# A change to a kernel

A Trainium2 kernel in raw Bass. Each change is traced through the code before it is run; then its result is given, and at the end why.

## The inputs

The reference program's inputs, by name, type and shape:

~~~text
L0_attn_a_x: float32 [1, 1024, 256]
L0_attn_a_norm_w: float32 [256]
L0_attn_a_wq: float32 [2048, 256]
L0_attn_a_wk: float32 [2048, 256]
L0_attn_a_wv: float32 [2048, 256]
L0_attn_a_wo: float32 [256, 2048]
L0_attn_a_qA: float32 [16, 256]
L0_attn_a_qB: float32 [2048, 16]
L0_attn_a_kA: float32 [16, 256]
L0_attn_a_kB: float32 [2048, 16]
L0_attn_a_vA: float32 [16, 256]
L0_attn_a_vB: float32 [2048, 16]
L0_attn_a_oA: float32 [16, 2048]
L0_attn_a_oB: float32 [256, 16]
L0_attn_b_Wq: float32 [256, 2048]
L0_attn_b_Wk: float32 [256, 512]
L0_attn_b_Wv: float32 [256, 512]
L0_attn_b_Wo: float32 [2048, 256]
L0_ffn_gate_w: float32 [16, 256]
L0_ffn_w_gate: float32 [16, 176, 256]
L0_ffn_w_up: float32 [16, 176, 256]
L0_ffn_w_down: float32 [16, 256, 176]
L0_ffn_sw_gate: float32 [352, 256]
L0_ffn_sw_up: float32 [352, 256]
L0_ffn_sw_down: float32 [256, 352]
~~~

## The kernel

This version passes the check below. Parts that the changes do not touch are left out, as marked.

~~~python
from contextlib import ExitStack
import numpy as np
import concourse.bass as bass
from concourse import mybir
F32 = mybir.dt.float32
F32R = mybir.dt.float32r
BF16 = mybir.dt.bfloat16
U32 = mybir.dt.uint32
ALU = mybir.AluOpType
ACT = mybir.ActivationFunctionType
AX = mybir.AxisListType
P = 128
T = 1024
NT = T // P
D = 256
NC = D // P
HALF = 512
LN_EPS = 1e-5
RMS_EPS = 1e-6
# ... lines 20 to 29 stand in the diff
DB = 64
CHB = 12
NE = 16
# ... lines 33 to 40 left out
WO_RING = 4
# ... lines 42 to 54 left out
def build(nc, d, out):
    ctx = ExitStack()
    with ctx:
        def sb(name, shape, dt=F32, c=ctx):
            return c.enter_context(nc.sbuf_tensor(name, shape, dt))
        sem = Sems(nc, ctx)
# ... lines 61 to 68 stand in the diff
        norm_w = sb("norm_w", [P, NC])
        stats = sb("stats", [P, NT, 6])
# ... lines 71 to 74 left out
        rope = sb("rope", [P, 2, T])
        ra = sb("ra", [P, 2, HALF])
        rb = sb("rb", [P, 2, HALF])
        own = ExitStack()
# ... lines 79 to 101 left out
            cinv = sb("cinv", [P, NT], c=own)
        ot = sb("ot", [P, 2, HA, HALF])
# ... lines 104 to 121 stand in the diff
            maska = sb("maska", [P, 2, KW], BF16, own)
# ... lines 123 to 131 stand in the diff
        own = ExitStack()
        with own:
            wb = sb("wb", [P, NC, 3 * P], c=own)
# ... lines 135 to 140 stand in the diff
            kh = sb("kh", [P, 2, 2, T], F32R, own)
            wvb_hi = qh[:, 1, 0, :].rearrange("p (c n) -> p c n", c=NC)
            wvb_lo = qh[:, 1, 1, :].rearrange("p (c n) -> p c n", c=NC)
# ... lines 144 to 165 left out
        def after(engine, name, n):
            if not isinstance(n, int) or n > 0:
                engine.wait_ge(sem(name), n)
# ... lines 169 to 187 left out
        def _(sp):
            for n in range(NT // 2):
                sp.dma_start(x[:, 2 * n:2 * n + 2, :],
                             d["x"][2 * n:2 * n + 2].rearrange("t p d -> p t d")).then_inc(sem(f"x_loaded{n}"), 16)
# ... lines 192 to 207 stand in the diff
            def out_proj(s, w, lora):
                if s == "a":
                    sp.wait_ge(sem("a_weff"), HA)
                else:
                    sp.wait_ge(sem("b_rot"), 6 * NG)
                if lora:
                    sp.dma_start(ob[:, :], d["ob"]).then_inc(sem(f"{s}_ob_loaded"), 16)
                for h in range(HA):
                    u = h % WO_RING
# ... lines 217 to 224 stand in the diff
                    if guard:
                        sp.wait_ge(sem(f"{s}_w_hi"), since(s, "w_hi") + j - 1)
                        sp.wait_ge(sem(f"{s}_w_lo"), since(s, "w_lo") + j - 1)
                    sp.dma_start(wf[:, u, :], d["wf"][j]).then_inc(sem(f"{s}_wf_loaded{u}"), 16)
                load(0, 0, False)
                sp.dma_start(wg[:, :, :], d["wg"]).then_inc(sem(f"{s}_consts"), 16)
                load(1, 1, False)
                sp.wait_ge(sem(f"{before}_oacc"), 2 * HA)
                sp.dma_start(iota[:, :, :], d["iota"]).then_inc(sem(f"{s}_iota"), 16)
# ... lines 234 to 239 left out
            sp.dma_start(wvb[:, :, :], d["wvb"]).then_inc(sem("b_wv_loaded"), 16)
            sp.dma_start(wb[:, :, :], d["wb"][0]).then_inc(sem("wb_loaded"), 16)
            sp.dma_start(rope[:, :, :], d["rope_b"]).then_inc(sem("b_consts"), 16)
            sp.dma_start(maskb[:, :], d["maskb"]).then_inc(sem("b_consts"), 16)
            def load_group(g):
                sp.wait_ge(sem("b_w_hi"), g)
                sp.wait_ge(sem("b_w_lo"), g)
                sp.dma_start(wb[:, :, :], d["wb"][g]).then_inc(sem("wb_loaded"), 16)
            def swap(n, r):
                sp.wait_ge(sem("b_raw"), n + 1)
                for src, dst in ((32, 0), (0, 32), (96, 64), (64, 96)):
                    sp.dma_start(rb[dst:dst + 32, r, :], raw[src:src + 32, r, :]).then_inc(
# ... lines 252 to 264 left out
            for n in range(NT // 2):
                sp.wait_ge(sem("g_added"), since("g", "added") + n + 1)
                sp.dma_start(out[2 * n:2 * n + 2].rearrange("t p d -> p t d"),
                             x[:, 2 * n:2 * n + 2, :]).then_inc(sem("stored"), 16)
            sp.wait_ge(sem("stored"), 16 * (NT // 2))
# ... lines 270 to 281 stand in the diff
                for t in range(4 * half, 4 * half + 4):
                    dve.wait_ge(me, since(s, "ln") + 4 * half + t + 1)
# ... lines 284 to 293 left out
            def normalized(s, half):
                dve.wait_ge(sem(f"{s}_rstd"), since(s, "rstd") + half + 1)
                for t in range(4 * half, 4 * half + 4):
                    v.tensor_scalar(z[:, t, :], x[:, t, :], mv[:, t, 0:1],
                                    rstd[:, 1 if s == "a" else 0, t:t + 1],
                                    ALU.subtract, ALU.mult).then_inc(sem(f"{s}_z"), 1)
# ... lines 300 to 305 left out
                for half in range(2):
                    normalized("a", half)
# ... lines 308 to 314 stand in the diff
                                                     scalar=norm_w[:, q % 2:q % 2 + 1], in1=hi,
                                                     op0=ALU.mult, op1=ALU.subtract)
# ... lines 317 to 319 left out
            def residual(s, half):
                if s in ("f", "g"):
                    dve.wait_ge(sem(f"{s}_down"), since(s, "down") + (HALF_0_DONE, 2 * NJ)[half])
                else:
                    dve.wait_ge(sem(f"{s}_oacc"), HA * (half + 1))
# ... lines 325 to 333 left out
            def add_norm(h):
                if h == 0:
                    dve.wait_ge(sem("a_zt"), 4)
                for t in (2 * h, 2 * h + 1):
                    v.tensor_scalar(z[:, t, :], x[:, t, :], mv[:, t, 0:1], rstd[:, 0, t:t + 1],
                                    ALU.subtract, ALU.mult).then_inc(sem("a_zz"), 1)
# ... lines 340 to 342 left out
            def rope_piece(bank, r, half, swaps):
                at = slice(HALF * half, HALF * half + HALF)
                v.tensor_tensor(ra[:, r, :], ps[:, bank, :], rope[:, 0, at], ALU.mult)
                for src, dst, n in swaps:
                    last = v.tensor_tensor(rb[dst:dst + n, r, :], ps[src:src + n, bank, :],
                                           rope[src:src + n, 1, at], ALU.mult)
                return last
            first_norm()
# ... lines 351 to 363 stand in the diff
                last.then_inc(sem("a_weff"), 1)
            def rope_a(h, piece):
# ... lines 366 to 369 left out
            def row_max(h, u, n):
                dve.wait_ge(sem("a_scores"), 4 * h + n + 1)
                after(dve, "a_exp", 4 * h + n - 3)
                bank = 2 + (n + 2 * u) % 4
                v.tensor_reduce(nmax[:, 2 * n:2 * n + 2], ps[:, bank, 0:2 * KW].rearrange("p (t k) -> p t k", t=2),
                                AX.X, ALU.max, negate=True).then_inc(sem("a_max"), 1)
            def row_inv(h, n):
                dve.wait_ge(sem("a_exp"), 4 * h + n + 1)
# ... lines 378 to 386 stand in the diff
                    elif kind == "max":
                        row_max(h, (u + dh) % 2, n)
                    elif kind == "inv":
# ... lines 390 to 401 stand in the diff
                                       in1=wo[:, h % WO_RING, :], op0=ALU.mult,
                                       op1=ALU.add).then_inc(sem("a_woe"), 1)
            def out_weight_lo(s, h):
                dve.wait_ge(sem(f"{s}_wo_hi"), h + 1)
                v.tensor_tensor(wos[:, h, 1, :], woe[:, h % 2, :] if s == "a" else wo[:, h % WO_RING, :],
                                wos[:, h, 0, :].bitcast(F32), ALU.subtract).then_inc(sem(f"{s}_wo_lo"), 1)
            def out_lo(s, half, h):
                n = HA * half + h
                dve.wait_ge(sem(f"{s}_ot_hi"), n + 1)
                v.tensor_tensor(ot_lo[:, n % OT_RING, :], ot[:, half, h, :], ot_hi[:, n % OT_RING, :].bitcast(F32),
                                ALU.subtract).then_inc(sem(f"{s}_ot_lo"), 1)
# ... lines 413 to 423 stand in the diff
                        residual(s, 0)
                    elif h == 3:
                        mean_square(nxt, s, 0)
# ... lines 427 to 430 left out
                    elif h == 9:
                        dve.wait_ge(sem(f"{nxt}_wg_hi"), since(nxt, "wg_hi") + 1)
                        v.tensor_tensor(wg_lo[:, :, :], wg[:, :, :], wg_hi[:, :, :].bitcast(F32),
                                        ALU.subtract).then_inc(sem(f"{nxt}_wg_lo"), 1)
                    elif h == 10:
# ... lines 436 to 443 stand in the diff
                                ALU.subtract).then_inc(sem(f"{s}_w_lo"), 1)
            out_proj("a", "f")
            def ffn(s, before):
# ... lines 447 to 453 left out
                def w_lo(j, slot, u):
                    ffn_weight_lo(s, j, slot, u)
# ... lines 456 to 460 left out
                def route_top(half):
# ... lines 462 to 466 left out
                    v.tensor_tensor(ex[:, four, :], lg[:, four, :], top[:, four, 0:1].broadcast_to([P, 4, NE]),
                                    ALU.subtract).then_inc(sem(f"{s}_shifted"), 1)
# ... lines 469 to 490 left out
                def step(k, half, b, routed, between=None):
                    dve.wait_ge(sem(f"{s}_silu"), since(s, "silu") + k + 1)
                    if routed:
                        v.tensor_tensor(sg[:, b, :], sg[:, b, :], cwu[:, HALF * half:HALF * half + HALF],
                                        ALU.mult).then_inc(sem(f"{s}_sgc"), 1)
                        dve.wait_ge(sem(f"{s}_sgc"), since(s, "sgc") + k + 1 - HEAD_STEPS)
                    dve.wait_ge(sem(f"{s}_u"), since(s, "u") + k + 1)
                    if not isinstance(k, int) or k >= 2:
                        dve.wait_ge(sem(f"{s}_h_hi"), since(s, "h_hi") + k - 1)
                    v.tensor_tensor(hf[:, b, :], ps[:, 2 + b, :], sg[:, b, :], ALU.mult).then_inc(sem(f"{s}_h"), 1)
                    if between is not None:
                        between()
                    dve.wait_ge(sem(f"{s}_h_hi"), since(s, "h_hi") + k + 1)
                    if not isinstance(k, int) or k >= 2:
                        dve.wait_ge(sem(f"{s}_down"), since(s, "down") + k - 1)
                    v.tensor_tensor(h_lo[:, b, :], hf[:, b, :], h_hi[:, b, :].bitcast(F32),
                                    ALU.subtract).then_inc(sem(f"{s}_h_lo"), 1)
# ... lines 508 to 513 left out
                step(0, 0, 0, False, lambda: logits_out(0))
                route_top(0)
# ... lines 516 to 522 stand in the diff
                route_top(1)
                step(4, 1, 0, False)
# ... lines 525 to 529 left out
                v.tensor_copy(cwu[:, HALF:T], ps[:, 2, :]).then_inc(sem(f"{s}_c_1"), 1)
# ... lines 531 to 594 left out
            def pt_lo_b(h, s):
                c = CHB * h + s
                first, n = chunk_columns(s)
# ... lines 598 to 650 left out
        def _(pool):
            g_ = nc.gpsimd
# ... lines 653 to 659 left out
            norm("a", 0)
# ... lines 661 to 669 stand in the diff
                if piece == 0:
                    after(pool, "a_scores", 4 * h - 4)
                at = HALF * (piece % 2)
                dst = qr[:, u, at:at + HALF] if piece < 2 else kr[:, u, PAD + at:PAD + at + HALF]
                g_.tensor_tensor(dst, ra[:, piece % 2, :], rb[:, piece % 2, :], ALU.add).then_inc(sem("a_rot"), 1)
# ... lines 675 to 681 stand in the diff
                for kind, dh, n in steps_a(("w_lo", "rotate", "norm"), i, u):
                    h = 2 * i + u + dh
                    if kind == "w_lo":
# ... lines 685 to 692 left out
            def w_lo_b(g):
                pool.wait_ge(sem("b_w_hi"), g + 1)
                after(pool, "b_proj", 6 * g)
                g_.tensor_tensor(wb_lo[:, :, :], wb[:, :, :], wb_hi[:, :, :].bitcast(F32),
                                 ALU.subtract).then_inc(sem("b_w_lo"), 1)
            def rot_b(n, piece, r=None):
                half = piece % 2
                r = half if r is None else r
                pool.wait_ge(sem(f"b_swapped{r}"), 64 * (n // 2 + 1) if isinstance(n, int) else 32 * n + 64 - 32 * half)
# ... lines 702 to 745 left out
        def _(act):
# ... lines 747 to 753 stand in the diff
                                            scale=norm_w[:, q % 2:q % 2 + 1])
                    else:
                        ins = s_.copy(xt_hi[:, q % 2, at], ps[:, bank + q % 2, :])
                    ins.then_inc(sem(f"{s}_xt_hi"), 1)
# ... lines 758 to 775 stand in the diff
                after(act, "a_inv", 4 * h + n - 3)
# ... lines 777 to 791 stand in the diff
                n = HA * half + h
                act.wait_ge(sem(f"{s}_ot"), OT_READY[s] * (h + 1))
                after(act, f"{s}_oacc", n - OT_RING + 1)
                s_.copy(ot_hi[:, n % OT_RING, :], ot[:, half, h, :]).then_inc(sem(f"{s}_ot_hi"), 1)
            def out_weight_hi(s, h):
                if s == "a":
                    act.wait_ge(sem("a_woe"), h + 1)
                    s_.copy(wos[:, h, 0, :], woe[:, h % 2, :]).then_inc(sem("a_wo_hi"), 1)
                else:
# ... lines 801 to 824 stand in the diff
                out_hi(s, 1, 1)
                for h in range(HA):
                    if h + 2 < HA:
                        out_hi(s, 1, h + 2)
                    if h == 6:
                        act.wait_ge(sem(f"{nxt}_consts"), since(nxt, "consts") + 16)
                        s_.copy(wg_hi[:, :, :], wg[:, :, :]).then_inc(sem(f"{nxt}_wg_hi"), 1)
                    elif h == 7:
                        ffn_weight_hi(nxt, 0, 0, 0)
                    elif h == 11:
# ... lines 835 to 840 stand in the diff
                    act.wait_ge(sem(f"{s}_down"), since(s, "down") + 2 * j - 5)
                elif j >= RING:
                    act.wait_ge(sem(f"{s}_down"), since(s, "down") + LAST_STEP[j - RING] + 1)
                s_.copy(wf_hi[:, slot, :], wf[:, u, :]).then_inc(sem(f"{s}_w_hi"), 1)
            out_proj("a", "f")
            def w_hi_b(g):
                act.wait_ge(sem("wb_loaded"), 16 * (g + 1))
                after(act, "b_proj", 6 * g)
                s_.copy(wb_hi[:, :, :], wb[:, :, :]).then_inc(sem("b_w_hi"), 1)
            def ffn(s, before):
# ... lines 851 to 854 left out
                def w_hi(j, slot, u):
                    return lambda: ffn_weight_hi(s, j, slot, u)
                def step(k, b, between=None):
                    act.wait_ge(sem(f"{s}_g"), since(s, "g") + k + 1)
                    if not isinstance(k, int) or k >= 2:
                        act.wait_ge(sem(f"{s}_h"), since(s, "h") + k - 1)
                    s_.activation(sg[:, b, :], ps[:, b, :], ACT.Silu).then_inc(sem(f"{s}_silu"), 1)
                    if between is not None:
                        between()
                    act.wait_ge(sem(f"{s}_h"), since(s, "h") + k + 1)
                    if not isinstance(k, int) or k >= 2:
                        act.wait_ge(sem(f"{s}_down"), since(s, "down") + k - 1)
                    s_.copy(h_hi[:, b, :], hf[:, b, :]).then_inc(sem(f"{s}_h_hi"), 1)
# ... lines 868 to 874 stand in the diff
                act.wait_ge(sem(f"{s}_shifted"), since(s, "shifted") + 2)
                s_.activation(ex[:, :, :], ex[:, :, :], ACT.Exp).then_inc(sem(f"{s}_ex"), 1)
# ... lines 877 to 879 left out
                s_.copy(cwu[:, 0:HALF], ps[:, 0, :]).then_inc(sem(f"{s}_c_0"), 1)
# ... lines 881 to 885 left out
                for k, j, half in TAIL:
                    n = SPLIT_IN_TAIL.get(k)
                    step(k, k % 2, None if n is None else w_hi(n, n % RING, n % 2))
                    if s == "f":
                        if k == HALF_0_DONE - 2:
                            act.wait_ge(sem("b_wv_loaded"), 16)
                            s_.copy(wvb_hi[:, :, :], wvb[:, :, :]).then_inc(sem("b_wv_hi"), 1)
# ... lines 893 to 925 left out
            def pt_hi_b(h, s):
                c = CHB * h + s
                first, n = chunk_columns(s)
# ... lines 929 to 937 left out
                for kind, dh, i in steps(("exp", "pt_hi", "o_low", "raw", "high"), g, hh):
# ... lines 939 to 997 left out
        def _(pe):
            t_ = nc.tensor
            def mm(o, l, r, start=True, stop=True):
                return t_.matmul(o, l, r, start=start, stop=stop)
            def norm(s, half, bank):
                for q in range(2 * half, 2 * half + 2):
                    for m in range(4):
                        t = 4 * (q // 2) + m
                        pe.wait_ge(sem(f"{s}_z"), since(s, "z") + t + 1)
                        last = t_.transpose(ps[:, bank + q % 2, P * m:P * m + P], z[:, t, P * (q % 2):P * (q % 2) + P],
                                            idf[:, :])
                    last.then_inc(sem(f"{s}_zt"), 1)
            def three(o, lhs, rhs, first=True, last=True):
                terms = [(lhs(c, a), rhs(c, b)) for c in range(NC) for a, b in ((0, 0), (0, 1), (1, 0))]
                for n, (l, r) in enumerate(terms):
# ... lines 1013 to 1032 stand in the diff
                    pe.wait_ge(sem("a_w_lo"), h + 1)
                if piece >= 2:
                    pe.wait_ge(sem("a_mul"), 4 * h + piece - 1)
# ... lines 1036 to 1042 stand in the diff
                      lambda c, a: (wqk_hi, wqk_lo)[a][:, u, c, w, :],
                      lambda c, b: xt(b, c, at, HALF)).then_inc(sem("a_qk"), 1)
            def values(i, piece):
                if piece == 0:
                    pe.wait_ge(sem("a_w_lo"), 2 * i + 2)
# ... lines 1048 to 1058 stand in the diff
                if n == 0:
                    pe.wait_ge(sem("a_rot"), 4 * h + 4)
# ... lines 1061 to 1064 left out
                bank = 2 + (n + 2 * u) % 4
                for m in range(2):
# ... lines 1067 to 1069 left out
                    last = mm(o, idb[:, :], maska[:, 0 if t == 0 else 1, :], False, True)
                last.then_inc(sem("a_scores"), 1)
# ... lines 1072 to 1099 stand in the diff
                    h = 2 * i + u + dh
                    if kind == "lora":
# ... lines 1102 to 1115 left out
            def out_proj(s, nxt):
                def step(half, h):
                    n = HA * half + h
                    if half == 0:
                        pe.wait_ge(sem(f"{s}_wo_lo"), h + 1)
                    pe.wait_ge(sem(f"{s}_ot_lo"), n + 1)
                    for m in range(4):
                        o = ps[:, ACC[s][half] + m // 2, D * (m % 2):D * (m % 2) + D]
                        for k, (a, w) in enumerate(((0, 0), (0, 1), (1, 0))):
                            ins = t_.matmul(o, (ot_hi, ot_lo)[a][:, n % OT_RING, P * m:P * m + P], wos[:, h, w, :],
                                            start=h == 0 and k == 0 and m % 2 == 0, stop=h == HA - 1 and k == 2,
# ... lines 1127 to 1135 stand in the diff
                    step(1, h)
# ... lines 1137 to 1139 left out
            def ffn(s, before):
                def logits_low(half):
                    pe.wait_ge(sem(f"{s}_xt_lo"), since(s, "xt_lo") + 2 * half + 2)
                    if half == 0:
                        pe.wait_ge(sem(f"{s}_wg_lo"), since(s, "wg_lo") + 1)
                    three(ps[0:NE, ACC[s][half], :], lambda c, a: (wg_hi, wg_lo)[a][:, c, :],
                          lambda c, b: xt(b, c, HALF * half, HALF)).then_inc(sem(f"{s}_logits_t"), 1)
                def logits_turned(half):
                    pe.wait_ge(sem(f"{s}_lgs"), since(s, "lgs") + half + 1)
                    for t in range(4 * half, 4 * half + 4):
                        last = t_.transpose(ps[:, ACC[s][half] + 1, NE * (t % 4):NE * (t % 4) + NE],
                                            lgs[:, P * t:P * t + P], idf[0:NE, 0:NE])
                    last.then_inc(sem(f"{s}_logits"), 1)
                def up(k, j, slot, half, b):
                    pe.wait_ge(sem(f"{s}_w_lo"), since(s, "w_lo") + j + 1)
# ... lines 1155 to 1157 left out
                    three(ps[:, b, :], lambda c, a: (wf_hi, wf_lo)[a][:, slot, P * c:P * c + P],
                          lambda c, p: xt(p, c, at, HALF)).then_inc(sem(f"{s}_g"), 1)
# ... lines 1160 to 1163 left out
                def down(k, slot, half, b, first=False, last=False):
                    pe.wait_ge(sem(f"{s}_h_lo"), since(s, "h_lo") + k + 1)
                    for m in range(4):
                        o = ps[:, ACC[s][half] + m // 2, D * (m % 2):D * (m % 2) + D]
                        for n, (a, w) in enumerate(((0, 0), (0, 1), (1, 0))):
                            ins = t_.matmul(o, (h_hi, h_lo)[a][:, b, P * m:P * m + P],
                                            (wf_hi, wf_lo)[w][:, slot, 2 * D:3 * D],
                                            start=first and n == 0 and m % 2 == 0, stop=last and n == 2,
                                            skip_group_check=True)
# ... lines 1173 to 1188 left out
                for t in range(NT):
                    last = t_.transpose(ps[:, 2 * (t // 4), P * (t % 4):P * (t % 4) + P],
# ... lines 1191 to 1238 left out
            def scores(h, g, kp, hh, i):
# ... lines 1240 to 1244 left out
                bank = 2 * (i % 2)
# ... lines 1246 to 1253 left out
            def turn(h, par, s):
# ... lines 1255 to 1260 left out
                first, n = chunk_columns(s)
                base = 4 if s < 8 else 0
                for m in range(first, first + n):
                    last = t_.transpose(ps[:, 4 + s % 2, P * m:P * m + P],
                                        pb(par, base + m)[:, P * block:P * block + P], idf[:, :])
                last.then_inc(sem("b_turned"), 1)
            def products(h, g, gp, hh, s):
                c = CHB * h + s
                first, n = chunk_columns(s)
                bank = 6 if s < 8 else 7
# ... lines 1271 to 1344 left out
    for kind in kinds:
        piece = kind in PIECES
# ... lines 1347 to 1358 left out
DUE_A = {
    "scores": [-2814, -2697, 374, 3456],
    "max": [-5526, -2751, -703, 2846],
    "exp": [-3466, -584, -433, 2074],
    "inv": [-3918, -2077, 933, 3313],
# ... lines 1364 to 1380 stand in the diff
    found = []
    for kind in kinds:
        for n, due in enumerate(DUE_A[kind]):
            if kind in PAIRED:
                behind, at = divmod(due - 10000 * u, 20000)
                if at >= 10000:
                    continue
                exists = not isinstance(i, int) or 0 <= i - behind < HA // 2
            else:
                behind, at = divmod(due, 10000)
                exists = not isinstance(i, int) or 0 <= 2 * i + u - behind < HA
# ... lines 1392 to 1397 stand in the diff
def pieces_before(g, hh):
    done = sum(due < 10000 * hh + DUE["products"][8] for due in DUE["proj"])
    return 6 * g + 6 + (0 if isinstance(g, int) and g == NG - 1 else done)
def chunk_columns(slot):
    first = max(0, slot - 4) if slot < 8 else slot - 8
# ... lines 1403 to 1406 left out
ACC = {"a": (6, 4), "f": (6, 4), "b": (4, 6), "g": (4, 6)}
# ... lines 1408 to 1427 left out
def loads(n, u, each):
    return (each // 2) * n + each - (each // 2) * u
def rope_table(half, copies, scale, by_source):
    inv = (1.0 / 10000.0 ** (np.arange(half, dtype=np.float32) / half)).astype(np.float32)
# ... lines 1432 to 1437 left out
def kernel(**inputs):
# ... lines 1439 to 1446 left out
    m["idf"] = np.eye(P, dtype=f)
    m["idb"] = np.eye(P, dtype=f).astype(bf16)
# ... lines 1449 to 1462 stand in the diff
    seen = (k > q) & (k <= q + WIN)
# ... lines 1464 to 1491 left out
~~~

## The check

Each version is built for the chip and then run in the instruction-level simulator with its race detector on. The run must end, and the outputs must be finite and agree with the reference within bounds. A version can fail by a data race, a semaphore race, a deadlock, NaN or inf, wrong values, a read of memory that it has not written, or a refusal by the build. The simulator fills memory that was never written with NaN and refuses most reads of bytes that still belong to an earlier tile.

## Change 1, to the kernel above

~~~diff
--- before.py
+++ after.py
@@ -20,10 +20,11 @@
 HA = 16
 WIN = 64
 PAD = WIN
-TP = PAD + T + PAD
-NV = TP // P
 KW = WIN + P
 RANK = 16
+LR = 3 * RANK
+LO = 64
+OR = 80
 LORA_SCALE = 1.0 / RANK
 NG = 8
 QPG = 4
@@ -61,8 +62,8 @@
         ps = ctx.enter_context(nc.psum_tensor("ps", [P, 8, HALF], F32))
         x = sb("x_res", [P, NT, D])
         z = sb("z", [P, NT, D])
-        xt_hi = sb("xt_hi", [P, NC, TP], F32R)
-        xt_lo = sb("xt_lo", [P, NC, TP], F32R)
+        xt_hi = sb("xt_hi", [P, NC, T], F32R)
+        xt_lo = sb("xt_lo", [P, NC, T], F32R)
         yt = sb("yt", [P, 2 * NC, HALF])
         idf = sb("idf", [P, P])
         idb = sb("idb", [P, P], BF16)
@@ -104,18 +105,21 @@
         own = ExitStack()
         with own:
             wa = sb("wa", [P, 2, NC, 3, P], c=own)
-            lb = sb("lb", [3 * RANK, 2, 3 * P], c=own)
-            la = sb("la", [3 * RANK, NC, P], c=own)
-            wef = sb("wef", [P, 2, NC, 3, P], c=own)
+            lb = sb("lb", [P, 2, 3 * P], c=own)
+            lb_hi = sb("lb_hi", [P, 2, 3 * P], F32R, own)
+            lb_lo = sb("lb_lo", [P, 2, 3 * P], F32R, own)
+            la = sb("la", [P, NC, P], c=own)
+            las = sb("las", [P, NC, P], F32R, own)
+            wef = sb("wef", [P, NC, 3, P], c=own)
             wqk_hi = sb("wqk_hi", [P, 2, NC, 2, P], F32R, own)
             wqk_lo = sb("wqk_lo", [P, 2, NC, 2, P], F32R, own)
             wv_hi = sb("wv_hi", [P, NC, 2, P], F32R, own)
             wv_lo = sb("wv_lo", [P, NC, 2, P], F32R, own)
             qr = sb("qr", [P, 2, T], c=own)
             kr = sb("kr", [P, 2, PAD + T], c=own)
-            va = sb("va", [P, 2, NV, 2, P], c=own)
+            va = sb("va", [P, 2, NT, 2, P], c=own)
             pa = sb("pa", [P, NT, 2 * P], c=own)
-            pta = sb("pta", [P, 2, HALF], c=own)
+            pta = sb("pta", [P, 2, NT * KW], c=own)
             nmax = sb("nmax", [P, NT], c=own)
             rsum = sb("rsum", [P, NT], c=own)
             rinv = sb("rinv", [P, NT], c=own)
@@ -123,9 +127,10 @@
         own = ExitStack()
         with own:
             wo = sb("wo", [P, WO_RING, D], c=own)
-            oa = sb("oa", [RANK, WO_RING, P], c=own)
-            ob = sb("ob", [RANK, D], c=own)
+            ob = sb("ob", [OR, D], c=own)
+            ob_s = sb("ob_s", [OR, D], F32R, own)
             woe = sb("woe", [P, 2, D], c=own)
+            oa_s = sb("oa_s", [OR, HA, P], F32R, own)
             ot_hi = sb("ot_hi", [P, OT_RING, HALF], F32R, own)
             ot_lo = sb("ot_lo", [P, OT_RING, HALF], F32R, own)
             wos = sb("wos", [P, HA, 2, D], F32R, own)
@@ -135,6 +140,7 @@
             wb_hi = sb("wb_hi", [P, NC, 3 * P], F32R, own)
             wb_lo = sb("wb_lo", [P, NC, 3 * P], F32R, own)
             wvb = yt[:, 0:NC, :]
+            oa = yt[0:OR, :, :].rearrange("p a n -> p (a n)").rearrange("p (h d) -> p h d", h=HA)
             vb = ot[:, 0, :, :].rearrange("p (g k) (t d) -> p g k t d", k=2, d=DB)[:, :, 1, :, :]
             raw = sb("raw", [P, 2, HALF], c=own)
             qh = sb("qh", [P, 2, 2, T], F32R, own)
@@ -192,16 +198,17 @@
             sp.dma_start(idf[:, :], d["idf"]).then_inc(sem("ident_loaded"), 16)
             sp.dma_start(idb[:, :], d["idb"]).then_inc(sem("ident_loaded"), 16)
             sp.dma_start(norm_w[:, :], d["norm_w"]).then_inc(sem("ident_loaded"), 16)
-            sp.dma_start(la[:, :, :], d["la"]).then_inc(sem("a_consts"), 16)
+            sp.dma_start(la[:, :, :], d["la"]).then_inc(sem("a_la_loaded"), 16)
             sp.dma_start(maska[:, :, :], d["maska"]).then_inc(sem("a_consts"), 16)
             sp.dma_start(rope[:, :, :], d["rope_a"]).then_inc(sem("a_consts"), 16)
             def load_head(h, u, guard):
                 if guard:
                     sp.wait_ge(sem("a_weff"), h - 1)
+                sp.dma_start(lb[:, u, :], d["lb"][h]).then_inc(sem(f"lb_loaded{u}"), 16)
                 sp.dma_start(wa[:, u, :, :, :], d["wa"][h]).then_inc(sem(f"wa_loaded{u}"), 16)
-                sp.dma_start(lb[:, u, :], d["lb"][h]).then_inc(sem(f"wa_loaded{u}"), 16)
             load_head(0, 0, False)
             load_head(1, 1, False)
+            sp.dma_start(oa, d["oa"]).then_inc(sem("oa_loaded"), 16)
             with sp.Fori(1, HA // 2) as i:
                 for u in range(2):
                     load_head(2 * i + u, u, True)
@@ -217,8 +224,6 @@
                     if h >= WO_RING:
                         sp.wait_ge(sem(f"{s}_woe" if lora else f"{s}_wo_lo"), h - WO_RING + 1)
                     sp.dma_start(wo[:, u, :], d[w][h]).then_inc(sem(f"{s}_wo_loaded{u}"), 16)
-                    if lora:
-                        sp.dma_start(oa[:, u, :], d["oa"][h]).then_inc(sem(f"{s}_wo_loaded{u}"), 16)
             def ffn(s, before):
                 sp.wait_ge(sem(f"{before}_oacc"), HA)
                 def load(j, u, guard):
@@ -270,12 +275,8 @@
         @block.vector
         def _(dve):
             v = nc.vector
-            v.memset(xt_hi[:, :, 0:PAD].bitcast(F32), 0.0)
-            v.memset(xt_hi[:, :, PAD + T:TP].bitcast(F32), 0.0)
-            v.memset(xt_lo[:, :, 0:PAD].bitcast(F32), 0.0)
-            v.memset(xt_lo[:, :, PAD + T:TP].bitcast(F32), 0.0)
             v.memset(kr[:, :, 0:PAD], 0.0)
-            v.memset(pa[:, :, KW:2 * P], 0.0)
+            v.memset(pa[:, :, 0:WIN], 0.0)
             v.memset(negh[:, :, :], -0.5).then_inc(sem("padded"), 1)
             def variance(s, half):
                 me = sem(f"{s}_ln")
@@ -308,7 +309,7 @@
             def norm_lo(s, half, bank):
                 for q in range(2 * half, 2 * half + 2):
                     dve.wait_ge(sem(f"{s}_xt_hi"), since(s, "xt_hi") + q + 1)
-                    at = slice(PAD + HALF * (q // 2), PAD + HALF * (q // 2) + HALF)
+                    at = slice(HALF * (q // 2), HALF * (q // 2) + HALF)
                     hi = xt_hi[:, q % 2, at].bitcast(F32)
                     if s == "a":
                         ins = v.scalar_tensor_tensor(out=xt_lo[:, q % 2, at], in0=ps[:, bank + q % 2, :],
@@ -351,13 +352,17 @@
             dve.wait_ge(sem("ident_loaded"), 48)
             norm_lo("a", 0, 0)
             norm_lo("a", 1, 2)
+            def low_rank_lo(h, u):
+                dve.wait_ge(sem("a_lb_hi"), h + 1)
+                v.tensor_tensor(lb_lo[0:LO, u, :], lb[0:LO, u, :], lb_hi[0:LO, u, :].bitcast(F32),
+                                ALU.subtract).then_inc(sem("a_lb_lo"), 1)
             def weff(h, u):
                 dve.wait_ge(sem("a_lora"), h + 1)
-                dve.wait_ge(sem(f"wa_loaded{u}"), loads(h, u, 32))
-                after(dve, "a_w_hi", h - 1)
-                after(dve, "a_w_lo", h - 1)
+                dve.wait_ge(sem(f"wa_loaded{u}"), loads(h, u, 16))
+                after(dve, "a_w_hi", h)
+                after(dve, "a_w_lo", h)
                 for c in range(NC):
-                    last = v.scalar_tensor_tensor(out=wef[:, u, c, :, :].rearrange("p m d -> p (m d)"),
+                    last = v.scalar_tensor_tensor(out=wef[:, c, :, :].rearrange("p m d -> p (m d)"),
                                                   in0=ps[:, c, 0:3 * P], scalar=LORA_SCALE,
                                                   in1=wa[:, u, c, :, :].rearrange("p m d -> p (m d)"),
                                                   op0=ALU.mult, op1=ALU.add)
@@ -378,9 +383,17 @@
                 after(dve, "a_pn", 4 * h + n - 3)
                 v.reciprocal(rinv[:, 2 * n:2 * n + 2], rsum[:, 2 * n:2 * n + 2]).then_inc(sem("a_inv"), 1)
             def head_a(i, ip, u):
-                for kind, dh, n in steps_a(("weff", "rope", "max", "inv"), i, u):
+                if isinstance(i, int) and 2 * i + u == HA - 1:
+                    dve.wait_ge(sem("a_oa_hi"), 1)
+                    v.tensor_tensor(oa_s[LO:OR, :, :], oa[LO:OR, :, :], oa_s[LO:OR, :, :].bitcast(F32),
+                                    ALU.subtract).then_inc(sem("a_oa_lo"), 1)
+                    v.tensor_tensor(ob_s[32:LO, :], ob[32:LO, :], ob_s[32:LO, :].bitcast(F32),
+                                    ALU.subtract).then_inc(sem("a_oa_lo"), 1)
+                for kind, dh, n in steps_a(("lb_lo", "weff", "rope", "max", "inv"), i, u):
                     h = 2 * i + u + dh
-                    if kind == "weff":
+                    if kind == "lb_lo":
+                        low_rank_lo(h, (u + dh) % 2)
+                    elif kind == "weff":
                         weff(h, (u + dh) % 2)
                     elif kind == "rope":
                         rope_a(h, n)
@@ -390,12 +403,15 @@
                         row_inv(h, n)
                 if isinstance(i, int) and 0 <= 2 * i + u < 4:
                     add_norm(2 * i + u)
-            dve.wait_ge(sem("a_consts"), 48)
+            dve.wait_ge(sem("a_la_hi"), 1)
+            v.tensor_tensor(las[LO:P, :, :], la[LO:P, :, :], las[LO:P, :, :].bitcast(F32),
+                            ALU.subtract).then_inc(sem("a_la_lo"), 1)
+            dve.wait_ge(sem("a_consts"), 32)
             all_pairs(dve, head_a)
             dve.wait_ge(sem("a_xz"), NT)
             def low_rank_added(h):
                 dve.wait_ge(sem("a_ol"), h + 1)
-                dve.wait_ge(sem(f"a_wo_loaded{h % WO_RING}"), 32 * (h // WO_RING + 1))
+                dve.wait_ge(sem(f"a_wo_loaded{h % WO_RING}"), 16 * (h // WO_RING + 1))
                 after(dve, "a_wo_hi", h - 1)
                 after(dve, "a_wo_lo", h - 1)
                 v.scalar_tensor_tensor(out=woe[:, h % 2, :], in0=ps[:, h % 2, 0:D], scalar=LORA_SCALE,
@@ -413,11 +429,12 @@
             def out_proj(s, nxt):
                 if s == "a":
                     low_rank_added(0)
+                    low_rank_added(1)
                 for h in range(HA):
-                    if s == "a" and h + 1 < HA:
-                        low_rank_added(h + 1)
                     out_weight_lo(s, h)
                     out_lo(s, 0, h)
+                    if s == "a" and h + 2 < HA:
+                        low_rank_added(h + 2)
                 for h in range(HA):
                     out_lo(s, 1, h)
                     if h == 1:
@@ -436,8 +453,10 @@
                         ffn_weight_lo(nxt, 0, 0, 0)
                     elif h == 12:
                         norm_lo(nxt, 0, 0)
-                    elif h == 14:
+                    elif h == 13:
                         ffn_weight_lo(nxt, 1, 1, 1)
+                    elif h == 15:
+                        ffn_weight_lo(nxt, 2, 2, 0)
             def ffn_weight_lo(s, j, slot, u):
                 dve.wait_ge(sem(f"{s}_w_hi"), since(s, "w_hi") + j + 1)
                 v.tensor_tensor(wf_lo[:, slot, :], wf[:, u, :], wf_hi[:, slot, :].bitcast(F32),
@@ -516,7 +535,6 @@
                 norm_lo(s, 1, ACC[before][1])
                 step(1, 0, 1, False)
                 route_chosen(0)
-                w_lo(2, 2, 0)
                 step(2, 0, 0, False)
                 w_lo(3, 3, 1)
                 step(3, 1, 1, False, lambda: logits_out(1))
@@ -661,9 +679,9 @@
             norm("a", 1)
             def w_lo(h, u):
                 pool.wait_ge(sem("a_w_hi"), h + 1)
-                g_.tensor_tensor(wqk_lo[:, u, :, :, :], wef[:, u, :, 0:2, :], wqk_hi[:, u, :, :, :].bitcast(F32),
+                g_.tensor_tensor(wqk_lo[:, u, :, :, :], wef[:, :, 0:2, :], wqk_hi[:, u, :, :, :].bitcast(F32),
                                  ALU.subtract)
-                g_.tensor_tensor(wv_lo[:, :, u, :], wef[:, u, :, 2, :], wv_hi[:, :, u, :].bitcast(F32),
+                g_.tensor_tensor(wv_lo[:, :, u, :], wef[:, :, 2, :], wv_hi[:, :, u, :].bitcast(F32),
                                  ALU.subtract).then_inc(sem("a_w_lo"), 1)
             def rot(h, u, piece):
                 pool.wait_ge(sem("a_mul"), 4 * h + piece + 1)
@@ -675,7 +693,7 @@
             def p_norm(h, n):
                 pool.wait_ge(sem("a_inv"), 4 * h + n + 1)
                 two = slice(2 * n, 2 * n + 2)
-                g_.tensor_tensor(pa[:, two, 0:KW], pa[:, two, 0:KW],
+                g_.tensor_tensor(pa[:, two, WIN:2 * P], pa[:, two, WIN:2 * P],
                                  rinv[:, two].unsqueeze(2).broadcast_to([P, 2, KW]),
                                  ALU.mult).then_inc(sem("a_pn"), 1)
             def head_a(i, ip, u):
@@ -747,7 +765,7 @@
             s_ = nc.scalar
             def norm(s, half, bank):
                 for q in range(2 * half, 2 * half + 2):
-                    at = slice(PAD + HALF * (q // 2), PAD + HALF * (q // 2) + HALF)
+                    at = slice(HALF * (q // 2), HALF * (q // 2) + HALF)
                     act.wait_ge(sem(f"{s}_zt"), since(s, "zt") + q + 1)
                     if s == "a":
                         ins = s_.activation(xt_hi[:, q % 2, at], ps[:, bank + q % 2, :], ACT.Copy,
@@ -758,18 +776,23 @@
             act.wait_ge(sem("ident_loaded"), 48)
             norm("a", 0, 0)
             norm("a", 1, 2)
+            act.wait_ge(sem("a_la_loaded"), 16)
+            s_.copy(las[:, :, :], la[:, :, :]).then_inc(sem("a_la_hi"), 1)
+            def low_rank_hi(h, u):
+                act.wait_ge(sem(f"lb_loaded{u}"), loads(h, u, 16))
+                after(act, "a_lora", h - 1)
+                s_.copy(lb_hi[:, u, :], lb[:, u, :]).then_inc(sem("a_lb_hi"), 1)
             def w_hi(h, i, u):
                 act.wait_ge(sem("a_weff"), h + 1)
                 after(act, "a_qk", 4 * h - 4)
-                after(act, "a_v", 5 * i)
-                s_.copy(wqk_hi[:, u, :, :, :], wef[:, u, :, 0:2, :])
-                s_.copy(wv_hi[:, :, u, :], wef[:, u, :, 2, :]).then_inc(sem("a_w_hi"), 1)
+                after(act, "a_v", 4 * i)
+                s_.copy(wqk_hi[:, u, :, :, :], wef[:, :, 0:2, :])
+                s_.copy(wv_hi[:, :, u, :], wef[:, :, 2, :]).then_inc(sem("a_w_hi"), 1)
             def v_out(i, ip, piece):
-                act.wait_ge(sem("a_v"), 5 * i + piece + 1)
+                act.wait_ge(sem("a_v"), 4 * i + piece + 1)
                 after(act, "a_pv", 8 * i - 8)
-                n = 2 if piece < 4 else 1
-                s_.copy(va[:, ip, 2 * piece:2 * piece + n, :, :].rearrange("p t u d -> p (t u d)"),
-                        ps[:, piece % 2, 0:n * 2 * P]).then_inc(sem("a_vout"), 1)
+                s_.copy(va[:, ip, 2 * piece:2 * piece + 2, :, :].rearrange("p t u d -> p (t u d)"),
+                        ps[:, piece % 2, :]).then_inc(sem("a_vout"), 1)
             def exps(h, u, n):
                 act.wait_ge(sem("a_max"), 4 * h + n + 1)
                 after(act, "a_turned", 4 * h + n - 3)
@@ -777,15 +800,16 @@
                 bank = 2 + (n + 2 * u) % 4
                 for m in range(2):
                     t = 2 * n + m
-                    last = s_.activation(pa[:, t, 0:KW], ps[:, bank, KW * m:KW * m + KW], ACT.Exp,
+                    last = s_.activation(pa[:, t, WIN:2 * P], ps[:, bank, KW * m:KW * m + KW], ACT.Exp,
                                          bias=nmax[:, t:t + 1], accum_out=rsum[:, t:t + 1])
                 last.then_inc(sem("a_exp"), 1)
-            def pt_out(h, n):
+            def pt_out(h, u, n):
                 act.wait_ge(sem("a_turned"), 4 * h + n + 1)
-                after(act, "a_pv", 4 * h + n - 1)
-                s_.copy(pta[:, n % 2, :], ps[:, 6 + n % 2, :]).then_inc(sem("a_pt"), 1)
+                after(act, "a_pv", 4 * h - 4)
+                first, w = chunk_a(n)
+                s_.copy(pta[:, u, first:first + w], ps[:, 6 + n % 2, 0:w]).then_inc(sem("a_pt"), 1)
             def o_out(h, u, half):
-                act.wait_ge(sem("a_pv"), 4 * h + 2 * half + 2)
+                act.wait_ge(sem("a_pv"), 4 * h + half + 3)
                 s_.copy(ot[:, half, h, :],
                         ps[:, 2 + 2 * u + half, :]).then_inc(sem("a_ot"), 1)
             def out_hi(s, half, h):
@@ -801,24 +825,38 @@
                     act.wait_ge(sem(f"b_wo_loaded{h % WO_RING}"), 16 * (h // WO_RING + 1))
                     s_.copy(wos[:, h, 0, :], wo[:, h % WO_RING, :]).then_inc(sem("b_wo_hi"), 1)
             def head_a(i, ip, u):
-                for kind, dh, n in steps_a(("w_hi", "v_out", "exp", "pt", "o_out"), i, u):
+                if isinstance(i, int) and 2 * i + u == HA:
+                    for h in range(2):
+                        out_hi("a", 0, h)
+                        out_weight_hi("a", h)
+                if isinstance(i, int) and 2 * i + u == HA - 1:
+                    act.wait_ge(sem("oa_loaded"), 16)
+                    act.wait_ge(sem("a_ob_loaded"), 16)
+                    act.wait_ge(sem("a_lora"), HA)
+                    s_.copy(ob_s[:, :], ob[:, :])
+                    s_.copy(oa_s[:, :, :], oa).then_inc(sem("a_oa_hi"), 1)
+                for kind, dh, n in steps_a(("lb_hi", "w_hi", "v_out", "exp", "pt", "o_out"), i, u):
                     h = 2 * i + u + dh
-                    if kind == "w_hi":
+                    if kind == "lb_hi":
+                        low_rank_hi(h, (u + dh) % 2)
+                    elif kind == "w_hi":
                         w_hi(h, i + (u + dh) // 2, (u + dh) % 2)
                     elif kind == "v_out":
                         v_out(i + dh, (ip + dh) % 2, n)
                     elif kind == "exp":
                         exps(h, (u + dh) % 2, n)
                     elif kind == "pt":
-                        pt_out(h, n)
+                        pt_out(h, (u + dh) % 2, n)
                     elif kind == "o_out":
                         o_out(h, (u + dh) % 2, n)
             all_pairs(act, head_a)
             def out_proj(s, nxt):
-                out_hi(s, 0, 0)
-                out_hi(s, 0, 1)
+                if s == "b":
+                    out_hi(s, 0, 0)
+                    out_hi(s, 0, 1)
                 for h in range(HA):
-                    out_weight_hi(s, h)
+                    if s == "b" or h > 1:
+                        out_weight_hi(s, h)
                     if h + 2 < HA:
                         out_hi(s, 0, h + 2)
                 out_hi(s, 1, 0)
@@ -835,6 +873,8 @@
                         norm(nxt, 0, 0)
                     elif h == 12:
                         ffn_weight_hi(nxt, 1, 1, 1)
+                    elif h == 14:
+                        ffn_weight_hi(nxt, 2, 2, 0)
             def ffn_weight_hi(s, j, slot, u):
                 act.wait_ge(sem(f"{s}_wf_loaded{u}"), since(s, f"wf_loaded{u}") + loads(j, u, 16))
                 if not isinstance(j, int):
@@ -868,7 +908,6 @@
                 logits_low(0)
                 step(0, 0)
                 step(1, 1, lambda: norm(s, 1, ACC[before][1]))
-                ffn_weight_hi(s, 2, 2, 0)
                 step(2, 0, w_hi(3, 3, 1))
                 logits_low(1)
                 step(3, 1)
@@ -1013,20 +1052,23 @@
                     ins = mm(o, l, r, start=first and n == 0, stop=last and n == len(terms) - 1)
                 return ins
             def xt(part, c, a, n):
-                return (xt_hi, xt_lo)[part][:, c, PAD + a:PAD + a + n]
+                return (xt_hi, xt_lo)[part][:, c, a:a + n]
             pe.wait_ge(sem("ident_loaded"), 48)
             norm("a", 0, 0)
             norm("a", 1, 2)
-            pe.wait_ge(sem("a_consts"), 48)
+            pe.wait_ge(sem("a_consts"), 32)
             def lora(h, i, u):
-                pe.wait_ge(sem(f"wa_loaded{u}"), loads(h, u, 32))
+                pe.wait_ge(sem("a_lb_lo"), h + 1)
+                if isinstance(h, int) and h == 0:
+                    pe.wait_ge(sem("a_la_lo"), 1)
                 after(pe, "a_mul", 4 * h - 4)
                 if u == 0:
-                    after(pe, "a_vout", 5 * i)
+                    after(pe, "a_vout", 4 * i)
                 elif isinstance(h, int) and h == 1:
                     pe.wait_ge(sem("a_weff"), 1)
                 for c in range(NC):
-                    last = mm(ps[:, c, 0:3 * P], la[:, c, :], lb[:, u, :])
+                    mm(ps[:, c, 0:3 * P], las[:, c, :], lb_hi[:, u, :], True, False)
+                    last = mm(ps[:, c, 0:3 * P], las[0:LO, c, :], lb_lo[0:LO, u, :], False, True)
                 last.then_inc(sem("a_lora"), 1)
             def qk(h, u, piece):
                 if piece == 0:
@@ -1036,7 +1078,7 @@
                 elif not (isinstance(h, int) and h == HA - 1):
                     pe.wait_ge(sem("a_weff"), h + 2)
                 else:
-                    pe.wait_ge(sem("a_vout"), 5 * (HA // 2))
+                    pe.wait_ge(sem("a_vout"), 4 * (HA // 2))
                 w = piece // 2
                 at = HALF * (piece % 2)
                 three(ps[:, piece % 2, :],
@@ -1048,11 +1090,11 @@
                 if piece < 2:
                     pe.wait_ge(sem("a_mul"), 8 * i + 3 + piece)
                 else:
-                    pe.wait_ge(sem("a_vout"), 5 * i + piece - 1)
-                for m in range(2 if piece < 4 else 1):
+                    pe.wait_ge(sem("a_vout"), 4 * i + piece - 1)
+                for m in range(2):
                     t = 2 * piece + m
                     last = three(ps[:, piece % 2, 2 * P * m:2 * P * m + 2 * P],
-                                 lambda c, a: xt(a, c, P * t - PAD, P),
+                                 lambda c, a: xt(a, c, P * t, P),
                                  lambda c, b: (wv_hi, wv_lo)[b][:, c, :, :].rearrange("p u d -> p (u d)"))
                 last.then_inc(sem("a_v"), 1)
             def scores_a(h, u, n):
@@ -1072,28 +1114,35 @@
             def turn_a(h, n):
                 pe.wait_ge(sem("a_pn"), 4 * h + n + 1)
                 after(pe, "a_pt", 4 * h + n - 1)
-                for m in range(4):
-                    last = t_.transpose(ps[:, 6 + n % 2, P * m:P * m + P],
-                                        pa[:, 2 * n + m // 2, P * (m % 2):P * (m % 2) + P], idf[:, :])
-                last.then_inc(sem("a_turned"), 1)
+                at = WIN if n else 0
+                t_.transpose(ps[:, 6 + n % 2, at:at + P], pa[:, 2 * n, P:2 * P], idf[:, :])
+                if n:
+                    t_.transpose(ps[:, 6 + n % 2, 0:WIN], pa[0:WIN, 2 * n, 0:P], idf[0:WIN, 0:WIN])
+                at += P
+                t_.transpose(ps[:, 6 + n % 2, at:at + WIN], pa[0:WIN, 2 * n + 1, 0:P], idf[0:WIN, 0:WIN])
+                at += WIN
+                t_.transpose(ps[:, 6 + n % 2, at:at + P], pa[:, 2 * n + 1, P:2 * P],
+                             idf[:, :]).then_inc(sem("a_turned"), 1)
             def products_a(h, i, ip, u, n):
                 pe.wait_ge(sem("a_pt"), 4 * h + n + 1)
-                pe.wait_ge(sem("a_vout"), 5 * i + n + 2)
-                for m in range(2):
-                    t = 2 * n + m
-                    o = ps[:, 2 + 2 * u + t // 4, P * (t % 4):P * (t % 4) + P]
-                    for b in range(2):
-                        last = mm(o, va[:, ip, t + b, u, :], pta[:, n % 2, P * (2 * m + b):P * (2 * m + b) + P],
-                                  b == 0, b == 1)
+                pe.wait_ge(sem("a_vout"), 4 * i + n + 1)
+                for b in range(max(0, 2 * n - 1), 2 * n + 1 if n < 3 else NT):
+                    q, end = P * b, min(P * b + KW, T)
+                    while q < end:
+                        w = min(end, HALF * (q // HALF) + HALF) - q
+                        last = t_.matmul(ps[:, 2 + 2 * u + q // HALF, q % HALF:q % HALF + w], va[:, ip, b, u, :],
+                                         pta[:, u, KW * b + q - P * b:KW * b + q - P * b + w],
+                                         start=b == 0 or q == HALF, stop=True, skip_group_check=True)
+                        q += w
                 last.then_inc(sem("a_pv"), 1)
             def low_rank_a(h):
-                pe.wait_ge(sem(f"a_wo_loaded{h % WO_RING}"), 32 * (h // WO_RING + 1))
                 after(pe, "a_woe", h - 1)
-                mm(ps[:, h % 2, 0:D], oa[:, h % WO_RING, :], ob[:, :]).then_inc(sem("a_ol"), 1)
+                mm(ps[:, h % 2, 0:D], oa_s[:, h, :], ob_s[:, :]).then_inc(sem("a_ol"), 1)
             def head_a(i, ip, u):
-                if isinstance(i, int) and 2 * i + u == HA:
+                if isinstance(i, int) and 2 * i + u == HA - 1:
                     pe.wait_ge(sem("a_mul"), 4 * HA)
-                    pe.wait_ge(sem("a_ob_loaded"), 16)
+                    pe.wait_ge(sem("a_vout"), 4 * (HA // 2))
+                    pe.wait_ge(sem("a_oa_lo"), 2)
                     low_rank_a(0)
                     low_rank_a(1)
                 for kind, dh, n in steps_a(("lora", "qk", "values", "scores", "turn", "products"), i, u):
@@ -1127,9 +1176,9 @@
                                             skip_group_check=True)
                     ins.then_inc(sem(f"{s}_oacc"), 1)
                 for h in range(HA):
-                    step(0, h)
                     if s == "a" and h + 2 < HA:
                         low_rank_a(h + 2)
+                    step(0, h)
                 for h in range(HA):
                     if h == 0:
                         pe.wait_ge(sem(f"{s}_ot"), OT_ALL[s])
@@ -1364,17 +1413,19 @@
     "norm": [-1286, 252, 5740, 8099],
     "turn": [3024, 3161, 3794, 7608],
     "pt": [1207, 1472, 2634, 7879],
-    "products": [3717, 5961, 10934, 11408],
+    "products": [3717, 5961, 8000, 10934],
     "qk": [-11595, -10158, -8812, -6881],
     "rope": [-12107, -11071, -10381, -8168],
     "rotate": [-10532, -8716, -2282, -2146],
-    "o_out": [6909, 10401],
+    "o_out": [8300, 10401],
     "lora": [-23336],
     "weff": [-26505],
     "w_hi": [-22148],
     "w_lo": [-20996],
-    "values": [-5947, -5197, -5193, -4867, -4660],
-    "v_out": [-6442, -5984, -5916, -4629, -3917],
+    "lb_hi": [-29900],
+    "lb_lo": [-29800],
+    "values": [-5947, -5197, -4867, -4660],
+    "v_out": [-6442, -5984, -4629, -3917],
 }
 PAIRED = ("values", "v_out")
 def steps_a(kinds, i, u):
@@ -1392,6 +1443,9 @@
             if exists:
                 found.append((at, kind, -behind, n))
     return [step[1:] for step in sorted(found)]
+def chunk_a(n):
+    first = max(0, 2 * n * KW - WIN)
+    return first, 2 * n * KW + KW + P - first
 def head_at(g, gp, hh, dh):
     dg, hh = divmod(hh + dh, QPG)
     return g + dg, (gp + dg) % 2, hh
@@ -1449,14 +1503,19 @@
     m["norm_w"] = a["attn_a_norm_w"].reshape(NC, P).T
     w = np.stack([a["attn_a_wq"], a["attn_a_wk"], a["attn_a_wv"]]).reshape(3, HA, P, NC, P)
     m["wa"] = w.transpose(1, 4, 3, 0, 2)
-    m["la"] = np.concatenate([a["attn_a_qA"], a["attn_a_kA"], a["attn_a_vA"]]).reshape(3 * RANK, NC, P)
+    la = np.concatenate([a["attn_a_qA"], a["attn_a_kA"], a["attn_a_vA"]]).reshape(LR, NC, P)
+    m["la"] = np.zeros((P, NC, P), f)
+    m["la"][0:LR] = m["la"][LO:LO + LR] = la
     lb = np.zeros((HA, 3, RANK, 3, P), f)
     for n, key in enumerate(("qB", "kB", "vB")):
         lb[:, n, :, n, :] = a[f"attn_a_{key}"].reshape(HA, P, RANK).transpose(0, 2, 1)
-    m["lb"] = lb.reshape(HA, 3 * RANK, 3 * P)
+    m["lb"] = np.zeros((HA, P, 3 * P), f)
+    m["lb"][:, 0:LR] = m["lb"][:, LO:LO + LR] = lb.reshape(HA, LR, 3 * P)
     m["wo_a"] = a["attn_a_wo"].T.reshape(HA, P, D)
-    m["oa"] = a["attn_a_oA"].reshape(RANK, HA, P).transpose(1, 0, 2)
-    m["ob"] = a["attn_a_oB"].T
+    m["oa"], m["ob"] = np.zeros((OR, HA, P), f), np.zeros((OR, D), f)
+    for row in (0, 32, LO):
+        m["oa"][row:row + RANK] = a["attn_a_oA"].reshape(RANK, HA, P)
+        m["ob"][row:row + RANK] = a["attn_a_oB"].T
     m["rope_a"] = rope_table(64, 1, 128.0 ** -0.25, True)
     m["rope_b"] = rope_table(32, 2, 64.0 ** -0.25, False)
     q, k = np.arange(P)[:, None], np.arange(KW)[None, :]
~~~

### Trace

1. Hunks in order.
 - Constants: `TP` and `NV` go; `LR=48`, `LO=64`, `OR=80` arrive.
 - `xt_hi`/`xt_lo` lose their padding.
 - `lb`, `la` widen to 128 rows; `lb_hi`, `lb_lo`, `las` are new; `wef` is single-buffered; `va` has 8 tiles; `pta` is `[P,2,NT*KW]`.
 - `oa` becomes a view of `yt`; `ob_s`, `oa_s` are new.
 - SP: `a_la_loaded`, `lb_loaded{u}`, `oa_loaded`; `a_consts` falls to 32 and `wa_loaded` to 16 per head.
 - DVE: padding memsets go, the `pa` memset moves to columns 0:64; `low_rank_lo`, `weff`, the `las`/`oa_s`/`ob_s` residues and the out_proj order change.
 - Pool: `w_lo` and `p_norm` indices. ACT: `low_rank_hi`, `w_hi`, `v_out`, `exps`, `pt_out`, `o_out`, early out_proj work, FFN weight 2.
 - PE: `lora`, `values`, `turn_a`, `products_a`, `low_rank_a`.
 - `DUE_A`, `chunk_a`, and host arrays.

2. LoRA operands. ACT copies all of `las`, then DVE makes rows 64:128 `la - las` after `a_la_hi`. The first matmul sums la_hi·lb_hi (rows 0:48) and la_lo·lb_hi (rows 64:112); the second, on rows 0:64, adds la_hi·lb_lo. Host padding rows are zero, so no unwritten row is read. `lora(0)` waits `a_la_lo` ≥ 1 and `a_lb_lo` ≥ 1.

3. Can `lb[u]` or `lb_hi[u]` be overwritten early? `load_head(h)` waits `a_weff` ≥ h-1, so weff(h-2) is done; that waited `a_lora`, which waited `a_lb_lo`, which waited `a_lb_hi`. For `lb_hi`, `after(act, "a_lora", h - 1)` means lora(h-2) has completed. DVE writes `lb_lo` after `a_lb_hi` ≥ h+1, which carries the same order.

4. Single `wef`. weff(h) waits `a_w_hi` ≥ h and `a_w_lo` ≥ h, so both readers of head h-1 are done; h=0 needs none. By `divmod`, weff(h) sits in slot h-3 at 3495, while w_hi(h-1) and w_lo(h-1) sit in slot h-4. No cycle arises.

5. Values counts. Four pieces of two tiles fill `va` tiles 0..7. `a_v` and `a_vout` rise by 4 per pair; every 5 became 4: `4 * i + piece + 1`, `4 * i + piece - 1`, `4 * (HA // 2)` = 32. `after(act, "a_pv", 8 * i - 8)` still fits, since `a_pv` rises 4 per head. Consistent.

6. Column meaning in `pa`. `exps` now fills columns 64:256, so column c of tile t is key 128t-128+c; 0:64 is zeroed by `v.memset(pa[:, :, 0:WIN], 0.0)`. Columns 128:256 are key block t, columns 0:128 block t-1. By `(k > q) & (k <= q + WIN)`, only queries 0..62 reach back, so transposing `pa[0:WIN, t, 0:P]` suffices.

7. `turn_a` against `chunk_a`. n=0 lays 128+64+128 = 320 columns; chunk (0, 320). n=1 lays 64+128+64+128 = 384; first = 2·192-64 = 320. n=2: 704..1088. n=3: 1088..1472. Each block b starts at 192b with 128 own queries, then 64 of the next tile. Layout and bank width (384 of 512) agree. `pta[u]` reuse waits `a_pv` ≥ 4(h-1), so head h-2 is finished.

8. `products_a`, availability. n=0 runs b=0; n=1 b=1,2; n=2 b=3,4; n=3 b=5,6,7. n=2 needs columns to 960, chunk 2 reaches 1088. b=7 is cut at `T`: w=128, columns 1344..1472, all written. `va` tile 2n+1 at most is covered by `a_vout` ≥ 4i+n+1.

9. `products_a`, accumulation, u=0. In bank 2: b=0 has q=0, w=192, start. b=1 covers 128..320 with no start: 128..191 add, 192..319 overwrite on clear bits. b=2 covers 256..448 likewise. b=3 has end 576: first q=384, w=128 in bank 2, then q=512, w=64 in bank 3. The latter has `q == HALF`, so start=True writes columns 0:64 and clears that bank's other bits.

10. Next in the same n=2 loop, b=4: q = 128·4 = 512, end = 704, w=192. Is start again true? `start=b==0 or q==HALF` depends only on q, and q is 512. So b=4 also starts in bank 3, over columns 0:192. The Trainium skill's PSUM page says a `first_mm` matmul clears the bank's bits and overwrites its outputs. Columns 0:64, holding block 3's contribution to queries 512..575, are replaced rather than added to. Nothing else rebuilds them: b=5 starts at q=640. `skip_group_check=True` asks for the group not to be checked.

11. Consequence: in every head, queries 512..574 lose the part of their normalized attention that falls on keys 449..511. The probabilities were already divided by the full row sum, so the output is finite but short by a large share. It feeds `ot`, the projection and the residual. PE issues b=3 before b=4 and, by the skill's PSUM page, matmuls start and complete in program order, so the loss holds on every schedule.

12. `o_out` half 0 waits `a_pv` ≥ 4h+3, thus n≤2, which includes b=3's last write in the lower bank; half 1 waits 4h+4. `scores_a` has omitted waits, so its guard on those banks cannot be read here. Visible schedule: o_out(h,0) in slot h at 8300, half 1 in slot h+1 at 401, the next head's scores of those banks at 374 and 3456. PE product 3 at 934 does not depend on the 3456 step. No visible cycle.

13. Out-projection operands. `oa_s` rows are hi (0), hi (32), lo (64); `ob_s` rows are hi, lo, hi, giving the three terms. ACT waits `a_lora` ≥ 16 and `a_ob_loaded`, which follows `a_weff` ≥ 16. If the second pool reuses the first's addresses in order, `oa_s` at 8192..16384 lies over `lb` through `la`, dead by then. PE waits `a_oa_lo` ≥ 2. Other users of `yt` are omitted.

14. Out-projection order. ACT in slot 16 waits `a_woe` 1 and 2; DVE's last pair work falls in slot 15, and PE gave `a_ol` 1 and 2 in slot 15. Then `low_rank_a(h+2)` needs `a_woe` ≥ h+1, already produced. ACT's FFN weight 2 at h=14 may wait for a load issued after `oacc` reaches 32, but its last `out_hi` ran at h=13 and DVE does `out_lo(s, 1, 15)` before its own wait. No cycle.

15. Weighing: the visible waits for LoRA, `wef`, `pta` and the early projection close, and no operand looks illegal. The certain fault is the second start at q=512 in step 10, numeric and silent. The forecast is a completed run with finite outputs that disagree with the reference in rows 512..574 first.

Verdict before the run: it gives wrong values (chance of passing: 4 in 100).

### Result

The version deadlocked.

~~~text
DeadlockException: Deadlock detected!
simulate(): machine quiescent with 26 timeline(s) still parked — deadlock:
  core 0 I-109: parked on SemWait { wait: SyncWait { sync_type: semaphore, id: 118, ant_name: Some("a_woe"), wait_mode: sem_ge_imm, wait_value: Some(1), wait_reg: None }, receive_overhead_ns: 0 }
  core 0 I-12699: parked on SemWait { wait: SyncWait { sync_type: semaphore, id: 170, ant_name: Some("a_oa_lo"), wait_mode: sem_ge_imm, wait_value: Some(2), wait_reg: None }, receive_overhead_ns: 29 }
  core 0 I-1338: parked on SemWait { wait: SyncWait { sync_type: semaphore, id: 161, ant_name: Some("a_scores"), wait_mode: sem_ge_imm, wait_value: Some(63), wait_reg: None }, receive_overhead_ns: 11 }
  core 0 I-5777: parked on SemWait { wait: SyncWait { sync_type: semaphore, id: 164, ant_name: Some("a_inv"), wait_mode: sem_ge_imm, wait_value: Some(63), wait_reg: None }, receive_overhead_ns: 35 }
[cut]
~~~

## Trying a fix

PE stands at `a_oa_lo` ≥ 2, ahead of slot 15's steps. DVE stands at `a_scores` ≥ 63: `row_max` of head 15, n=2, whose due -703 puts it in slot 14 at 9297. `scores` due 374 puts its producer in PE slot 15, behind PE's wait. DVE gives `a_oa_lo` only at the front of its slot 15, so the two wait on each other. Pool's `a_inv` ≥ 63 follows; `a_woe` ≥ 1 fits SP's load at h=4; the rest is cut. Changing PE's condition from `HA` to `HA - 1` set it off. PE must issue the scores before waiting; slot 16 supplies that and leaves the early preparation on ACT and DVE. Also mended is step 10's second start: only block 3 may open bank 3.

~~~diff
--- before.py
+++ after.py
@@ -1133,5 +1133,5 @@
                         last = t_.matmul(ps[:, 2 + 2 * u + q // HALF, q % HALF:q % HALF + w], va[:, ip, b, u, :],
                                          pta[:, u, KW * b + q - P * b:KW * b + q - P * b + w],
-                                         start=b == 0 or q == HALF, stop=True, skip_group_check=True)
+                                         start=b == 0 or (b == 3 and q == HALF), stop=True, skip_group_check=True)
                         q += w
                 last.then_inc(sem("a_pv"), 1)
@@ -1140,5 +1140,5 @@
                 mm(ps[:, h % 2, 0:D], oa_s[:, h, :], ob_s[:, :]).then_inc(sem("a_ol"), 1)
             def head_a(i, ip, u):
-                if isinstance(i, int) and 2 * i + u == HA - 1:
+                if isinstance(i, int) and 2 * i + u == HA:
                     pe.wait_ge(sem("a_mul"), 4 * HA)
                     pe.wait_ge(sem("a_vout"), 4 * (HA // 2))
~~~

PE can finish slot 15, so DVE, ACT and Pool advance and `a_oa_lo` reaches 2 before PE's slot 16 needs it. ACT's slot 16 wait on `a_woe` needs only PE's front products and DVE's work after the pairs. Block 4 now adds to block 3's 64 columns in bank 3. The remaining risk is a race in left-out guards or in the reused space of `oa_s` and `ot_hi`, which the deadlock may have hidden; a pass is likelier than not. Chance of passing: 80 in 100.

The patched version passed the check.

The pass confirms that the two hunks together build, end and agree; neither was tested alone, and the patched version was not run on a chip. It cures the cycle and gives up PE's slot 15 start. "PE must issue the scores before waiting" is too strong: raising `a_oa_lo` before `row_max(15, 2)`, with ACT's copies moved too, would also break the cycle by the printed waits. The forecast's "needs only" omits `a_wo_loaded`, from SP.

## Why change 1 failed

Each engine's waits stand in its program order, so a chip would hang too; the Trainium skill's page on hangs names an unsatisfiable set of semaphore waits as a cause. Before the change PE's block stood in slot 16, behind all scores, and waited on no residue from DVE. For bank 3, the second start overwrites where it should add, by the rule quoted in step 10.

The trace in hindsight. Step 13 stopped short. It listed "PE waits `a_oa_lo` ≥ 2" and never asked whether DVE could reach the increment. Step 12 had the key number, scores at 374, but checked it only against `o_out` and the PSUM banks before ending "No visible cycle", which is false: the printed waits and `DUE_A` show one. Step 14 checked the new slot 16 waits and left the slot 15 ones untested. Its claim that PE gave `a_ol` 1 and 2 in slot 15 is false, because PE never passes the wait that stands before them, so its "No cycle" fails too. `DUE_A` settles it: "scores" third entry 374 is slot h, while "max" third entry -703 is slot h-1.

The fault found in step 10 is real by the code and the PSUM rule quoted there. Its numeric effect was never seen in a run: the deadlock came first, and the patched version mends both faults at once. There, `b == 3 and q == HALF` holds for block 3's second piece and not for b=4. Step 15 is false where it says that the waits for the early projection close and forecasts a completed run: it ranked this silent numeric fault first without proving that the run ends.

To carry over. When a change adds a cross-engine wait or moves one earlier, list what the producing engine must pass before its increment, and check that none of those steps needs, directly or through another engine, something that the waiting engine issues only after the wait.
